# A change to a kernel

A Trainium2 kernel in raw Bass. Each change is traced through the code before it is run; then its result is given, and at the end why.

## The inputs

The reference program's inputs, by name, type and shape:

~~~text
x: float32 [3125, 128]
src: int32 [53125]
dst: int32 [53125]
edge_attr_4: float32 [53125, 4]
edge_type_64: int32 [53125]
L0_gnn_W_w: float32 [128, 128]
L0_gnn_W_b: float32 [128]
L0_gnn_a_w: float32 [4, 64]
L0_gnn_a_b: float32 [4]
L1_gnn_W: float32 [128, 128]
L2_gnn_agg_W: float32 [128, 128]
L2_gnn_agg_b: float32 [128]
L2_gnn_edge_W1: float32 [4, 128]
L2_gnn_edge_b1: float32 [128]
L2_gnn_edge_W2: float32 [128, 1]
L2_gnn_edge_b2: float32 [1]
L2_gnn_upd_W1: float32 [256, 128]
L2_gnn_upd_b1: float32 [128]
L2_gnn_upd_W2: float32 [128, 128]
L2_gnn_upd_b2: float32 [128]
L2_gnn_ln_g: float32 [128]
L2_gnn_ln_b: float32 [128]
L2_gnn_res_W: float32 [128, 128]
L3_gnn_W_self: float32 [128, 128]
L3_gnn_b_self: float32 [128]
L3_gnn_W_msg: float32 [128, 128]
L3_gnn_b_msg: float32 [128]
L3_gnn_rel_emb: float32 [64, 128]
~~~

## The kernel

This version passes the check below. Parts that the changes do not touch are left out, as marked.

~~~python
import concourse.bass as bass
from concourse import mybir
from contextlib import ExitStack
fp32 = mybir.dt.float32
bf16 = mybir.dt.bfloat16
fp32r = mybir.dt.float32r
i32 = mybir.dt.int32
ALU = mybir.AluOpType
ACT = mybir.ActivationFunctionType
AX = mybir.AxisListType.X
P = 128
F = 128
# ... lines 13 to 15 left out
ROW0 = F + H
KW = F + 2 * H
KB = 3
# ... lines 19 to 24 stand in the diff
NREL = 64
BIG = 1.0e30
PAD_DST = 1000000
# ... lines 28 to 31 left out
RBUF = 2
OBUF = 3
ABUF = 6
XBUF = 4
ACH = 5
CBUF = 6
RG = 3
RANK0 = 4096.0
def gnn_kernel(nc, ins, out):
    N = ins["x"].shape[0]
    E = ins["src"].shape[0]
    NB = -(-N // P)
    LASTR = N - (NB - 1) * P
    NN = NB * P
# ... lines 46 to 51 left out
    JN = NB + 1
    NT = NB * JN
    HT = JN // 2
    HW = HT * P
    NU = 2 * NB
    NBATCH = -(-NT // BT)
    BANKS = -(-NB // 4)
# ... lines 59 to 79 left out
    def blocks(i):
        return range(4 * i, min(4 * i + 4, NB))
    def nodes(i):
        return slice(blocks(i)[0], blocks(i)[-1] + 1)
# ... lines 84 to 87 left out
    def width(i):
        return len(blocks(i)) * P
# ... lines 90 to 98 left out
        q = [q for q in range(BANKS) if b in even(q)][0]
        return 4 * q + b - even(q)[0]
    def even_need(i):
# ... lines 102 to 107 stand in the diff
        return range(RG * g, min(RG * g + RG, NB))
    def kgroup(i):
        return range(KB * i, min(KB * i + KB, NB))
    tab = [nc.dram_tensor("tab0", (NN, ROW0), fp32, kind="Internal").ap()]
    tab += [nc.dram_tensor(f"tab{n}", (NN, F), fp32, kind="Internal").ap() for n in (1, 2, 3)]
    ndt = nc.dram_tensor("ndt", (NN, 2 * H), fp32, kind="Internal").ap()
    rows_d = nc.dram_tensor("rows_d", (2, NT * P), bf16, kind="Internal").ap()
    adj_d = nc.dram_tensor("adj_d", (BANKS, P, NB, 4 * P), bf16, kind="Internal").ap()
    crel_d = nc.dram_tensor("crel_d", (BANKS, NREL, 4 * P), fp32, kind="Internal").ap()
    rc_d = nc.dram_tensor("rc_d", (1, NN), fp32, kind="Internal").ap()
    ctx = ExitStack()
    with ctx:
        def sb(name, shape, dt=fp32):
            return ctx.enter_context(nc.sbuf_tensor(name, shape, dt))
        def sem(name):
            return ctx.enter_context(nc.semaphore(name))
# ... lines 124 to 135 left out
        ring = sb("ring", [P, 16640], bf16)
        big = sb("big", [P, 12928])
        X = sb("X", [P, NB, F])
        XT = sb("XT", [P, NN])
        T0 = sb("T0", [P, NB, ROW0])
        bias3 = T0[:, :, 0:F]
        T1_0, RC_0, AG_0, NX_0, BIG_W = 0, 3200, 6400, 9728, 12928
        T1f = big[:, T1_0:T1_0 + NN]
        T1 = T1f.rearrange("p (b f) -> p b f", f=F)
# ... lines 145 to 148 left out
        NX = big[:, NX_0:NX_0 + NN].rearrange("p (b f) -> p b f", f=F)
# ... lines 150 to 174 left out
        OH = ring[:, 0:2 * RG * OHW].rearrange("p (r i c j) -> p r i c j", r=2, i=RG, c=CW)
        CG = CW // 4
        PAIRS = ring[:, 3120:3120 + RG * OHW // 2].rearrange("p (g s j) -> p g s j", s=2, j=JN)
        QUADS = ring[:, 4000:4000 + 2 * RG * CG * JN].rearrange("p (r i g j) -> p r i g j", r=2, i=RG, g=CG)
        Wp = ring[:, 6240:6240 + 2 * PAYS * NBC].rearrange("p (b w c k t) -> p b w c k t", w=2, c=CW, k=3, t=2)
        sb2 = ring[:, 14240:14240 + 2 * RG * CW].rearrange("p (m t) -> p m t", t=2)
        LO = ring[:, 0:2 * P * CW].rearrange("p (r n c) -> p r n c", r=2, c=CW)
        Wk = ring[:, 12240:12240 + 2 * NBC].rearrange("p (b k c) -> p b k c", k=2, c=CW)
        sbm = ring[:, 13240:13240 + NBC].rearrange("p (b c) -> p b c", c=CW)
# ... lines 184 to 189 stand in the diff
        adjf = adjf_r[:, :].rearrange("p (r n) -> p r n", r=XBUF)
        identr = identr_r[:, :]
        crel = ring[:, 9472:9472 + 4 * 4 * P].bitcast(fp32).rearrange("p (r n) -> p r n", r=2)
        crelT = ring[:, 11520:11520 + 4 * CT].bitcast(fp32).rearrange("p (r n) -> p r n", r=2)
        adj3 = ring[:, 0:3 * ACH * 4 * P].rearrange("p (r k n) -> p r k n", r=3, k=ACH)
        crel3 = ring[:, 7680:7680 + 4 * 4 * P].bitcast(fp32).rearrange("p (r n) -> p r n", r=2)
        vo = sb("vo", [P, 3 * BT * (VW + P)])
        vals = vo[:, 0:3 * BT * VW].rearrange("p (r t k) -> p r t k", r=3, t=BT)
        ohd = vo[:, 3 * BT * VW:3 * BT * (VW + P)].rearrange("p (r t k) -> p r t k", r=3, t=BT)
# ... lines 199 to 219 left out
        SLr = sb("SLr", [P, 2, NT], bf16)
        SLd = vo[:, 1700:1700 + JN * BP].bitcast(bf16).rearrange("p (j b t) -> p j b t", j=JN, t=2)
        EWS = sb("EWS", [P, NT])
# ... lines 223 to 233 left out
        iota = sb("iota", [P, P])
# ... lines 235 to 288 left out
        S = sb("S", [4, U, P])
# ... lines 290 to 297 left out
        bself = sb("bself", [P, F])
        bmsg = sb("bmsg", [P, F])
# ... lines 300 to 327 left out
        cnt = sb("cnt", [P, NB])
        rc = sb("rc", [P, NB])
        PS = ctx.enter_context(nc.psum_tensor("PS", [P, 4096], fp32))
        def bank(i):
            return PS[:, 512 * i:512 * (i + 1)]
# ... lines 333 to 396 left out
        row_in = [[sem(f"row_in{k}_{r}") for r in range(RBUF)] for k in range(2)]
        hots_src = sem("hots_src")
        hots_dst = sem("hots_dst")
        gathered_up = sem("gathered_up")
        scattered = sem("scattered")
# ... lines 402 to 404 left out
        vals_ready = sem("vals_ready")
        sums_cp = sem("sums_cp")
        hots_wide = sem("hots_wide")
        cnt_ready = sem("cnt_ready")
# ... lines 409 to 423 left out
        ohs_ready = sem("ohs_ready")
        adj_mm = sem("adj_mm")
        rel_mm = sem("rel_mm")
# ... lines 427 to 439 stand in the diff
        mm2_add = sem("mm2_add")
        silu2 = sem("silu2")
        xr = sem("xr")
# ... lines 443 to 445 left out
        up1 = sem("up1")
        up1_sum = sem("up1_sum")
        up1_act = sem("up1_act")
# ... lines 449 to 456 stand in the diff
        g_tab = sem("g_tab")
        passed = sem("passed")
        g_max = sem("g_max")
# ... lines 460 to 477 left out
        def norm_wait(eng, n, piece=2):
            eng.wait_ge(norm_act, 3 * n - 2 + piece)
            if piece:
                eng.wait_ge(norm_dve, 2 * n - 2 + piece)
        def general_of(eng):
            eng.wait_ge(gen_ready, 1)
            return eng.value_load(gen_i[0:1, 0:1], min_val=0, max_val=1)
# ... lines 485 to 487 left out
            return 2 + NCH * (gen_own(L) + 2 * NB) + (L >= 2)
        def gen_past(L):
# ... lines 490 to 495 stand in the diff
            acts = sum(1 for n in range(s + 1) if on_act(n))
            if acts:
                eng.wait_ge(wide_act, acts)
            if s + 1 - acts:
                eng.wait_ge(wide_dve, s + 1 - acts)
        def chunk_of(s):
            return s // NB * NCK + s % NB // ACH
        def chunk(n):
# ... lines 504 to 510 stand in the diff
        @block.sync
        def _(sp):
# ... lines 513 to 530 left out
            sp.dma_start(X[:, 0:HNB, :], ins["x"][0:HNB * P, :].rearrange("(b p) f -> p b f", p=P)).then_inc(x_in, 16)
            sp.dma_start(X[:, HNB:NB - 1, :], ins["x"][HNB * P:(NB - 1) * P, :].rearrange("(b p) f -> p b f", p=P)).then_inc(x_in, 16)
            sp.dma_start(X[0:LASTR, NB - 1, :], ins["x"][(NB - 1) * P:N, :]).then_inc(x_in, 16)
# ... lines 534 to 546 left out
            def row_load(k, h, sem_, to=rows):
                sp.dma_start(to[:, k, h % RBUF, :], rows_d[k:k + 1, h * HW:(h + 1) * HW].to_broadcast([P, HW])).then_inc(sem_[h % RBUF], 16)
# ... lines 549 to 565 left out
            for h in range(RBUF, NU):
                if h >= 2 * RBUF:
                    sp.wait_ge(hots_src, 2 * (h - RBUF + 1))
                row_load(0, h, row_in[0])
                row_load(1, h, row_in[1])
            general = general_of(sp)
            with sp.If(general == 1):
                sp.dma_start(tab[0].rearrange("(b p) f -> p b f", p=P), T0[:, :, :]).then_inc(g_tab, 16)
                sp.wait_ge(g_nodes, 1)
                sp.dma_start(ndt.rearrange("(b p) f -> p b f", p=P), nodeE).then_inc(g_tab, 16)
# ... lines 576 to 578 left out
            sp.dma_start(rcB, rc_d.to_broadcast([P, NN])).then_inc(rc_out, 16)
            for q in range(BANKS):
                w = even_width(q)
# ... lines 582 to 606 stand in the diff
                    n = q * NCK + i
                    c0, c1 = i * ACH, min(i * ACH + ACH, NB)
                    if n == 3:
                        norm_wait(sp, 3)
# ... lines 611 to 620 stand in the diff
            for piece, (b0_, b1_) in enumerate(PIECES):
                norm_wait(sp, 5, piece)
                b1_ = min(b1_, NB - 1)
                sp.dma_start(out[b0_ * P:b1_ * P, :].rearrange("(b p) f -> p b f", p=P), X[:, b0_:b1_, :]).then_inc(out_done, 16)
            sp.dma_start(out[(NB - 1) * P:N, :], X[0:LASTR, NB - 1, :]).then_inc(out_done, 16)
            sp.wait_ge(out_done, 16 * 4)
        @block.gpsimd
        def _(pool):
            G = nc.gpsimd
            G.iota(iota_i[:, :], pattern=[[1, P]], base=0, channel_multiplier=0).then_inc(iotas, 1)
            G.iota(m16_i[:, :], pattern=[[0, P // 16], [1, 16]], base=0, channel_multiplier=0).then_inc(iotas, 1)
            G.iota(pcol_i[:, :], pattern=[[0, 1]], base=0, channel_multiplier=1).then_inc(iotas, 1)
            G.iota(thr_i[:, :], pattern=[[P, NB]], base=0, channel_multiplier=0).then_inc(iotas, 1)
            pool.wait_ge(consts, 1)
            G.memset(attr[MAIN:P, :], 0.0).then_inc(pool_consts, 1)
            pool.wait_ge(pool_consts, 1)
            G.memset(zeros[:, :], 0.0).then_inc(pool_consts, 1)
            G.memset(onesb[:, :], 1.0).then_inc(pool_consts, 1)
            G.memset(SLc[:, :, :, :], 0.0).then_inc(pool_consts, 1)
            G.memset(attrS[:, :, ATT:ATW], 1.0).then_inc(pool_consts, 1)
            pool.wait_ge(iotas, 4)
            G.tensor_copy(IJ[:, :], iota_i[:, 1:JN + 1]).then_inc(pool_consts, 1)
            G.tensor_copy(IB, iota_i[:, 1:NB + 1].unsqueeze(2).to_broadcast([P, NB, CW])).then_inc(pool_consts, 1)
            pool.wait_ge(base_ready, 1)
            pool.wait_ge(fields_ready, 1)
            for b in range(NB):
                at = pool.value_load(cbi[0:1, b:b + 1], min_val=0, max_val=NCH - CW)
                G.tensor_copy(Wk[:, b, :, :], comb[:, 0:2, bass.ds(at, CW)])
                G.tensor_copy(Wp[:, b, 0, :, :, :], comb[:, 2:5, bass.ds(at, CW)].rearrange("p k c -> p c k").unsqueeze(3).to_broadcast([P, CW, 3, 2])).then_inc(win_cp, 1)
            pool.wait_ge(attr_tr, 4)
            G.tensor_copy(IN, iota_i[:, :].unsqueeze(2).to_broadcast([P, P, CW])).then_inc(pool_consts, 1)
            for h in range(2):
                cs = slice(16 * HALF[h][0], 16 * (HALF[h][-1] + 1))
                pool.wait_ge(ew_act, 3 * h + 2)
                G.tensor_tensor(ewr[:, cs], EW[:, cs], ewp[:, 0, cs], ALU.subtract).then_inc(ew_sub, 1)
                pool.wait_ge(ew_act, 3 * h + 3)
                pool.wait_ge(ew_sub, 2 * h + 1)
                G.tensor_tensor(ewp[:, 2, cs], ewr[:, cs], ewp[:, 1, cs], ALU.subtract).then_inc(ew_sub, 1)
                pool.wait_ge(ew_sub, 2 * h + 2)
                for b in (range(0, EARLY), range(EARLY, NB))[h]:
                    at = pool.value_load(cbi[0:1, b:b + 1], min_val=0, max_val=NCH - CW)
                    G.tensor_copy(Wp[:, b, 1, :, :, :], ewp[:, :, bass.ds(at, CW)].rearrange("p k c -> p c k").unsqueeze(3).to_broadcast([P, CW, 3, 2])).then_inc(win_ew, 1)
            pool.wait_ge(place_done, NB)
            G.memset(vals[:, :, :, ROW0:VW], 1.0).then_inc(ones_col, 1)
            general = general_of(pool)
            def sums_gather(L):
                wide = ROW0 if L == 0 else F
                kind, ago = min(L, 1), max(L - 1, 0) * NCH
                with pool.Fori(0, NCH) as c:
                    pool.wait_ge(g_idxs[kind], c + (ago + 1))
                    pool.sem_inc(passed, 1)
                    G.indirect_dma_start(g_row[:, 0:wide], None, tab[L],
                                         bass.IndirectOffsetOnAxis(ap=g_idx[:, 0:1], axis=0)).then_inc(g_got[kind], 16)
                    if L == 0:
                        G.indirect_dma_start(g_nd, None, ndt,
                                             bass.IndirectOffsetOnAxis(ap=g_dix[:, 0:1], axis=0)).then_inc(g_got[kind], 16)
                    if L == 3:
                        G.indirect_dma_start(g_rel, None, ins["rel_emb"],
                                             bass.IndirectOffsetOnAxis(ap=g_dix[:, 0:1], axis=0)).then_inc(g_got[kind], 16)
            with pool.If(general == 1):
                pool.wait_ge(g_tab, 16)
                with pool.Fori(0, NCH) as c:
                    pool.wait_ge(g_max_i, c + 1)
                    pool.sem_inc(passed, 1)
                    G.indirect_dma_start(g_row, None, tab[0],
                                         bass.IndirectOffsetOnAxis(ap=g_idx[:, 0:1], axis=0)).then_inc(g_max_got, 16)
                pool.wait_ge(g_tab, 32)
# ... lines 688 to 690 left out
                pool.wait_ge(g_self, 1)
                G.tensor_tensor(NX.rearrange("p b (h f) -> p b h f", h=H), T0[:, :, 0:F].rearrange("p b (h f) -> p b h f", h=H),
                                wself[:, :, :].unsqueeze(3).to_broadcast([P, NB, H, FH]), ALU.mult).then_inc(g_self, 1)
# ... lines 694 to 717 stand in the diff
        def turn_steps(n):
            return [m for m in (2 * (n - REST), 2 * (n - REST) + 1) if 0 <= m < BANKS]
        def key_steps(n):
# ... lines 721 to 735 left out
        def xt_wait(eng, n, i):
            if i < HBANK:
                eng.wait_ge(xt_dve, (n - 1) * HBANK + i + 1)
            else:
                eng.wait_ge(xt_act, (n - 1) * (BANKS - HBANK) + i - HBANK + 1)
        @block.scalar
        def _(act):
# ... lines 743 to 840 left out
            def slots_twice(some):
# ... lines 842 to 844 left out
                C.copy(SLr2[:, ts, :], SLr[:, 1, ts].unsqueeze(2).to_broadcast([P, n, 2])).then_inc(pairs_ready, 1)
            def hots_widened(k, turn):
                n = len(batch(k))
                act.wait_ge(hots_dst, turn * NBATCH + k + 1)
                if k >= 3:
                    act.wait_ge(scattered, turn * NT + batch_end(k - 3))
# ... lines 851 to 888 left out
            def sums_copy(b):
                act.wait_ge(scattered, (b + 1) * JN)
                C.copy(SUMS[:, b, :], bank(6 + b % 2)[:, 0:VW]).then_inc(sums_cp, 1)
            for k in range(NBATCH):
                n = len(batch(k))
                act.wait_ge(z_ready, k + 1)
                if k >= 3:
                    act.wait_ge(scattered, batch_end(k - 3))
                C.activation(vals[:, k % 3, 0:n, F:ROW0], lz[:, k % 2, 0:n, :], ACT.Exp, bias=negc[:, 0:1]).then_inc(w_ready, 1)
# ... lines 898 to 906 left out
            general = general_of(act)
# ... lines 908 to 913 left out
            def deviations(n, h):
                s = slice(*((0, HNB), (HNB, NB))[h])
                act.wait_ge(var_ready, 2 * n - 1 + h)
                C.activation(rstd[:, s], mb[:, s], ACT.Sqrt, bias=eps[:, 0:1], scale=1.0 / F).then_inc(std_ready, 1)
# ... lines 918 to 931 left out
            def split(n, src, ready):
                for i in range(BANKS + 1):
                    if i < BANKS:
                        ready(i)
                        C.copy(XP[:, nodes(i), 0, :], src[:, nodes(i), :]).then_inc(xp_top, 1)
                    if i:
                        act.wait_ge(xp_rest, BANKS * n + i)
                        C.copy(XP[:, nodes(i - 1), 1, :], AG[:, cols(i - 1)].rearrange("p (b f) -> p b f", f=F)).then_inc(xp_mid, 1)
            C.copy(SLd, SLc[:, 1, :, :].unsqueeze(3).to_broadcast([P, JN, BP, 2])).then_inc(pairs_ready, 1)
            def round_rows(n, i):
                norm_wait(act, n, piece_of(i))
                C.copy(XH[:, nodes(i), :], X[:, nodes(i), :]).then_inc(xp_top, 1)
# ... lines 944 to 946 left out
            scaled_rows(X, range(0, QNB))
            for i in range(QBANK):
                round_rows(1, i)
            scaled_rows(X, range(QNB, HNB - 4))
# ... lines 951 to 953 left out
            scaled_rows(X, ACT2)
            act.wait_ge(rc_tr, 1)
            C.copy(crow[:, :], bank(7)[0:NB, 0:P]).then_inc(rc_cp, 1)
            def rel_rows(q):
# ... lines 958 to 964 stand in the diff
                for b in range(NB):
                    s = q * NB + b
                    act.wait_ge(adj_mm, s + 1)
                    if s >= XBUF:
# ... lines 969 to 975 stand in the diff
                    if q and b == 4:
                        rel_rows(q - 1)
                act.wait_ge(rel_mm, (q + 1) * NB)
                C.copy(crelT[:, q % 2, 0:w // 2], bank(5 + q % 2)[:, 0:w // 2]).then_inc(crelT_cp, 1)
            rel_rows(BANKS - 1)
            normalise(2, X)
            copy_xt(1)
            for i in range(BANKS):
# ... lines 984 to 999 stand in the diff
            normalise(3, T1)
            normalise(4, X)
# ... lines 1002 to 1004 left out
            for s in range(BANKS * NB):
                if on_act(s):
                    to, raw = to_widen(act, s)
                    C.copy(to, raw).then_inc(wide_act, 1)
            normalise(5, X)
        @block.vector
        def _(dve):
            done = [0]
            V = nc.vector
            def link(instr):
                done[0] += 1
                instr.then_inc(dve_order, 1)
                dve.wait_ge(dve_order, done[0])
            def loose(instr):
                done[0] += 1
                instr.then_inc(dve_order, 1)
                return done[0]
# ... lines 1022 to 1026 left out
            V.memset(X[:, NB - 1, :], 0.0).then_inc(padded, 1)
# ... lines 1028 to 1036 left out
            V.tensor_scalar(edge_f[0:NG, 2, :], edge_f[0:NG, 2, :], 0.0, float(NREL - 1), ALU.max, ALU.min).then_inc(edge_cast, 1)
# ... lines 1038 to 1066 left out
            V.tensor_scalar(comb[:, 4, :], TY[:, :], -float(NREL), None, ALU.add).then_inc(fields_ready, 1)
# ... lines 1068 to 1150 left out
            link(V.tensor_scalar(ov[:, :, :], rank[:, :, :], float(P), None, ALU.is_ge))
            loose(V.scalar_tensor_tensor(lo[:, :, :], ov[:, :, :], -float(P), rank[:, :, :], ALU.mult, ALU.add))
            link(V.tensor_tensor(dg[:, :, :], sbm, IB, ALU.is_equal))
            link(V.scalar_tensor_tensor(jr[:, :, :], dg[:, :, :], float(JN), sbm, ALU.mult, ALU.subtract))
            link(V.tensor_tensor(jr[:, :, :], jr[:, :, :], ov[:, :, :], ALU.mult))
            link(V.tensor_tensor(jr2[:, :, :, :].rearrange("p b c t -> p (b c) t"),
                                 jr[:, :, :].rearrange("p b c -> p (b c)").unsqueeze(2).to_broadcast([P, NBC, 2]),
                                 sbm.rearrange("p b c -> p (b c)").unsqueeze(2).to_broadcast([P, NBC, 2]), ALU.add))
            def slot_weights(b):
                dve.wait_ge(slots_cp, b + 1)
                v = bank(5 + b % 2)[:, 3 * JN:6 * JN].rearrange("p (k j) -> p j k", k=3)
                V.tensor_reduce(EWS[:, b * JN:(b + 1) * JN], v, AX, ALU.add).then_inc(ews_done, 1)
# ... lines 1163 to 1169 stand in the diff
                n = len(batch(k))
                if k >= 3:
                    dve.wait_ge(hots_wide, turn * NBATCH + k - 2)
                t = batch(k)
                dve.wait_ge(pairs_ready, 4 if turn else 1 + (t[-1] >= (NB - 1) * JN))
                V.tensor_tensor(ohb[:, k % 3, 0:n, :].rearrange("p t (h d) -> p t h d", d=2),
                                iotab[:, :].rearrange("p (h d) -> p h d", d=2).unsqueeze(1).to_broadcast([P, n, P // 2, 2]),
                                SLr2[:, t[0]:t[-1] + 1, :].unsqueeze(2).to_broadcast([P, n, P // 2, 2]), ALU.is_equal).then_inc(hots_dst, 1)
            def first_need(h):
                return max(0, (HT * h) // BT - 4)
# ... lines 1180 to 1236 left out
            def gathered(k, c0, c1):
                n = len(batch(k))
                a = -(-n // 3)
                v = PS[:, (k % 3) * 1024:(k % 3) * 1024 + 512 * a].rearrange("p (a m) -> p a m", a=a)
                return v[:, :, 0:GW * min(n, 3)].rearrange("p a (i m) -> p a i m", m=GW)[:, :, :, c0:c1]
# ... lines 1242 to 1261 left out
            def own_group(i, step):
                if step == 0:
                    dve.wait_ge(sums_cp, blocks(i)[-1] + 1)
# ... lines 1265 to 1267 left out
            for k in range(NBATCH):
                n = len(batch(k))
                a = -(-n // 3)
                dve.wait_ge(gathered_up, batch_end(k))
                zk = z[:, k % 2, 0:n, :].rearrange("p (a i) h -> p a i h", a=a)
                V.tensor_reduce(zk, gathered(k, F, F + 4 * H).rearrange("p a i (t h) -> p a i h t", t=4), AX, ALU.add).then_inc(z_step, 1)
# ... lines 1274 to 1283 left out
                V.tensor_tensor(va[:, :, :, 0:F].rearrange("p a i (h f) -> p a i h f", h=H),
                                gathered(k, 0, F).rearrange("p a i (h f) -> p a i h f", h=H),
                                va[:, :, :, F:ROW0].unsqueeze(4).to_broadcast([P, a, n // a, H, FH]), ALU.mult).then_inc(vals_ready, 1)
# ... lines 1287 to 1292 left out
            def sums(L):
                kind, K, past = min(L, 1), gen_own(L), gen_past(L)
# ... lines 1295 to 1306 left out
                dve.wait_ge(g_step[kind], past + 2)
                with dve.Fori(0, NCH) as c:
                    m = dve.snap(c * (K + 2 * NB))
                    if L == 0:
                        V.tensor_scalar(g_dcl, SD[:, 1, bass.ds(c, 1)], float(N - 1), None, ALU.min).then_inc(g_step[kind], 1)
# ... lines 1312 to 1343 left out
            general = general_of(dve)
# ... lines 1345 to 1383 left out
            V.reciprocal(rc[:, :], rc[:, :]).then_inc(cnt_ready, 1)
# ... lines 1385 to 1404 left out
            def normalise(dst, *steps):
# ... lines 1406 to 1420 left out
                def scale(h):
# ... lines 1422 to 1442 left out
            def split(n, src):
                def low(i):
                    dve.wait_ge(xp_mid, BANKS * (n - 1) + i + 1)
                    V.tensor_tensor(XP[:, nodes(i), 2, :], AG[:, cols(i)].rearrange("p (b f) -> p b f", f=F), XP[:, nodes(i), 1, :], ALU.subtract).then_inc(xp_low, 1)
                for i in range(BANKS):
                    dve.wait_ge(xp_top, BANKS * n + i + 1)
                    V.tensor_tensor(AG[:, cols(i)].rearrange("p (b f) -> p b f", f=F), src[:, nodes(i), :], XP[:, nodes(i), 0, :], ALU.subtract).then_inc(xp_rest, 1)
# ... lines 1450 to 1452 left out
            def set_hots(q, j, buf):
# ... lines 1454 to 1460 left out
                V.tensor_tensor(buf[:, 2 * OH1:2 * OH1 + CT].rearrange("p (n b) -> p n b", b=4), IN1[:, P - NREL:P, :],
                                d[:, 2, :].unsqueeze(1).to_broadcast([P, NREL, 4]), ALU.is_equal).then_inc(ohs_ready, 1)
# ... lines 1463 to 1468 left out
            for q in range(BANKS):
                if q >= 2:
                    dve.wait_ge(rel_mm, (q - 1) * NB)
                if q:
                    set_hots(q, NB, ohx[:, q % 2, :])
                for b in range(NB):
                    s = q * NB + b
                    if s >= 3:
                        dve.wait_ge(rel_mm, s - 2)
                    set_hots(q, b, ohs[:, s % 3, :])
                    if q == 0:
                        for i in range(BANKS):
                            if b == min(1 + i, NB - 1):
                                dve.wait_ge(xp_top, i + 1)
                                V.tensor_tensor(XL[:, nodes(i), :], X[:, nodes(i), :], XH[:, nodes(i), :].bitcast(fp32), ALU.subtract).then_inc(xp_rest, 1)
# ... lines 1484 to 1493 left out
            for i in range(BANKS):
                dve.wait_ge(mm2, i + 1)
                V.tensor_tensor(NX[:, nodes(i), :], psum4(i), bagg[:, :].unsqueeze(1).to_broadcast([P, len(blocks(i)), F]), ALU.add).then_inc(mm2_add, 1)
            split(1, T1)
            for i in range(BANKS):
                dve.wait_ge(silu2, i + 1)
                dve.wait_ge(xr, i + 1)
                V.tensor_tensor(NX[:, nodes(i), :], psum4(i), bu2[:, :].unsqueeze(1).to_broadcast([P, len(blocks(i)), F]), ALU.add).then_inc(xr_add, 1)
            loose(V.tensor_tensor(X[:, :, :], X[:, :, :], lnb[:, :].unsqueeze(1).to_broadcast([P, NB, F]), ALU.add))
            def sums_out2(q):
                dve.wait_ge(scattered, NT + JN * (blocks(q)[-1] + 1))
# ... lines 1505 to 1507 left out
            def sums_at(k):
                return [q for q in range(BANKS) if k == (JN * (blocks(q)[-1] + 1) - 1) // BT + 3]
# ... lines 1510 to 1512 left out
            for k in range(NBATCH):
                n = len(batch(k))
                a = -(-n // 3)
                if k:
                    for h in units_at(k):
# ... lines 1518 to 1527 stand in the diff
                if (JN * (blocks(q)[-1] + 1) - 1) // BT + 3 >= NBATCH:
                    sums_out2(q)
            with dve.If(general == 1):
# ... lines 1531 to 1538 left out
            def add_update(i):
                dve.wait_ge(up2, i + 1)
                return loose(V.tensor_tensor(NX[:, nodes(i), :], psum4(i), NX[:, nodes(i), :], ALU.add))
            for i in range(2):
                hidden_sum(i)
            normalise(T1, hidden_ahead, add_update, stats)
            def add_xb(i):
                dve.wait_ge(g_done, i + 1)
                return loose(V.tensor_tensor(NX[:, nodes(i), :], T1[:, nodes(i), :], X[:, nodes(i), :], ALU.add))
            normalise(X, add_xb, stats)
            for i in range(BANKS):
# ... lines 1550 to 1556 stand in the diff
                V.tensor_tensor(NX[:, nodes(i), :], psum4(i), bias3[:, nodes(i), :], ALU.add).then_inc(xr_add, 1)
            def sums_out3(q):
                dve.wait_ge(acc, BANKS + q + 1)
                V.tensor_tensor(AG[:, even_cols(q)], bank(6 + q % 2)[:, 0:even_width(q)], rcB[:, even_cols(q)], ALU.mult).then_inc(ag_ready, 1)
            for s in range(BANKS * NB):
                if not on_act(s):
                    to, raw = to_widen(dve, s)
# ... lines 1564 to 1570 stand in the diff
            settle()
            with dve.If(general == 1):
                sums(3)
            def add_message(i):
                dve.wait_ge(post, BANKS + i + 1)
                return loose(V.tensor_tensor(NX[:, nodes(i), :], psum4(i), NX[:, nodes(i), :], ALU.add))
            normalise(X, add_message, stats)
        @block.tensor
        def _(pe):
# ... lines 1580 to 1627 left out
            def rank_sums(b):
# ... lines 1629 to 1632 left out
                to = bank(5 + b % 3)
# ... lines 1634 to 1687 left out
            def slot_rows(q):
                n = len(blocks(q)) * JN
                pe.wait_ge(slots_cp, blocks(q)[-1] + 1)
# ... lines 1691 to 1695 left out
            def keys(i):
# ... lines 1697 to 1701 left out
                for k, b in enumerate(kgroup(i)):
                    to = bank(i % 4)[:, k * KW:(k + 1) * KW]
# ... lines 1704 to 1753 left out
            def spot(k, i):
                return (k % 3) * 1024 + 512 * (i // 3) + GW * (i % 3)
            def gather0(k):
                if k >= 3:
                    pe.wait_ge(vals_ready, k - 2)
                for i, t in enumerate(batch(k)):
                    h, l = t // HT, t % HT
                    pe.wait_ge(hots_src, 2 * h + 2)
                    to = spot(k, i)
# ... lines 1763 to 1793 left out
            def sums(L):
                kind, K, past = min(L, 1), gen_own(L), gen_past(L)
# ... lines 1796 to 1802 left out
                with pe.Fori(0, NCH) as c, pe.Fori(0, NB) as w:
                    m = pe.snap(c * (K + 2 * NB) + w * 2)
                    pe.wait_ge(g_step[kind], m + (past + K + 3))
# ... lines 1806 to 1809 left out
                pe.wait_ge(g_step[kind], past + gen_total(L))
            general = general_of(pe)
# ... lines 1812 to 1820 left out
            pe.wait_ge(cnt_ready, 1)
            T.transpose(bank(7)[0:NB, 0:P], rc[:, :], ident[:, :]).then_inc(rc_tr, 1)
            def build(s):
                q, b = s // NB, s % NB
                if b == 0:
                    pe.wait_ge(ohs_ready, q * JN + 2)
# ... lines 1827 to 1830 left out
                pe.wait_ge(ohs_ready, q * JN + b + 2)
# ... lines 1832 to 1850 left out
                o.then_inc(rel_mm, 1)
# ... lines 1852 to 1859 left out
            def apply1(s):
# ... lines 1861 to 1867 left out
                to = bank(3 + q % 2)
# ... lines 1869 to 1916 left out
                pe.wait_ge(xr_add, i + 1)
                T.matmul(PS[:, cols(i)], Wu1[:, 0, :], XT[:, cols(i)], start=True, stop=True).then_inc(upx, 1)
            pe.wait_ge(upx_cp, BANKS)
# ... lines 1920 to 1931 stand in the diff
                    o.then_inc(gathered_up, 1)
# ... lines 1933 to 1938 stand in the diff
                    if j == 0 and b % 4 == 0 and q >= 2:
                        pe.wait_ge(ag_ready, 1 * BANKS + q - 1)
                    T.matmul(bank(6 + q % 2)[:, (b % 4) * P:(b % 4 + 1) * P], vals[:, k % 3, i, 0:F], ohd[:, k % 3, i, :],
                             start=j == 0, stop=j == JN - 1).then_inc(scattered, 1)
            gather2(0)
            gather2(1)
            for k in range(NBATCH):
                if k + 2 < NBATCH:
                    gather2(k + 2)
                scatter2(k)
            with pe.If(general == 1):
# ... lines 1950 to 1966 left out
            for q in range(BANKS):
                w = even_width(q)
                to = bank(6 + q % 2)
                if q >= 2:
                    pe.wait_ge(ag_ready, 2 * BANKS + q - 1)
                for b in range(NB):
                    s = q * NB + b
                    widened(pe, s)
# ... lines 1975 to 1981 stand in the diff
            dense(post, lambda i: pe.wait_ge(ag_ready, 2 * BANKS + (even_need(i) if i < 6 else BANKS)), [(AG, WmT[:, :])])
_INS = {'x': 'x', 'src': 'src', 'dst': 'dst', 'attr': 'edge_attr_4', 'typ': 'edge_type_64',
        'W_w': 'L0_gnn_W_w', 'W_b': 'L0_gnn_W_b', 'a_w': 'L0_gnn_a_w', 'a_b': 'L0_gnn_a_b', 'W1': 'L1_gnn_W',
# ... lines 1985 to 2004 left out
~~~

## The check

Each version is built for the chip and then run in the instruction-level simulator with its race detector on. The run must end, and the outputs must be finite and agree with the reference within bounds. A version can fail by a data race, a semaphore race, a deadlock, NaN or inf, wrong values, a read of memory that it has not written, or a refusal by the build. The simulator fills memory that was never written with NaN and refuses most reads of bytes that still belong to an earlier tile.

## Change 1, to the kernel above

~~~diff
--- before.py
+++ after.py
@@ -19,6 +19,8 @@
 VW = ROW0 + 1
 GW = 160
 BT = 6
+FAR = 2
+GBUF = 4
 ATT = 96
 ATK = ATT + 3
 ATW = ATK + 1
@@ -102,6 +104,16 @@
         return 1 + [q for q in range(BANKS) if blocks(i)[-1] in even(q)][0]
     def batch(k):
         return range(BT * k, min(BT * k + BT, NT))
+    def near(k):
+        return batch(k)[:BT - FAR] if len(batch(k)) == BT else batch(k)
+    def far(k):
+        return batch(k)[len(near(k)):]
+    def near_until(t):
+        return sum(1 for k in range(NBATCH) for n in near(k) if n < t)
+    def far_batches(k):
+        return sum(1 for n in range(k + 1) if len(far(n)))
+    def far_uses(k):
+        return sum(1 for n in range(k % 3, k + 1, 3) if len(far(n)))
     def source(t):
         return t % JN if t % JN < NB else t // JN
     def trio(g):
@@ -184,6 +196,8 @@
         IB = ring[:, 13740:13740 + NBC].rearrange("p (b c) -> p b c", c=CW)
         OH1 = 128 * 4
         CT = NREL * 4
+        far_row = ring[:, 3328:3328 + 2 * NT].bitcast(i32)
+        far_sum = ring[:, 4640:4640 + 2 * NT].bitcast(fp32)
         ohs = ring[:, 0:3 * (2 * OH1 + CT)].rearrange("p (r n) -> p r n", r=3)
         ohx = ring[:, 3840:3840 + 2 * (2 * OH1 + CT)].rearrange("p (r n) -> p r n", r=2)
         adj = ring[:, 6400:6400 + ABUF * 4 * P].rearrange("p (r n) -> p r n", r=ABUF)
@@ -427,13 +441,13 @@
         adj_cp = sem("adj_cp")
         adjf_cp = sem("adjf_cp")
         identr_ready = sem("identr_ready")
-        adj_out = [sem(f"adj_out{n}") for n in range(ABUF)]
+        adj_io = [sem(f"adj_io{n}") for n in range(ABUF)]
         applied = sem("applied")
         acc = sem("acc")
         crel_cp = sem("crel_cp")
         crel_tr = sem("crel_tr")
         crelT_cp = sem("crelT_cp")
-        crel_out = [sem(f"crel_out{n}") for n in range(2)]
+        crel_io = [sem(f"crel_io{n}") for n in range(2)]
         ag_ready = sem("ag_ready")
         post = sem("post")
         mm2 = sem("mm2")
@@ -449,8 +463,10 @@
         up2 = sem("up2")
         g_done = sem("g_done")
         bias3_step = sem("bias3_step")
-        adj_in = [sem(f"adj_in{n}") for n in range(CBUF)]
-        crel_in = [sem(f"crel_in{n}") for n in range(2)]
+        rows2_out = sem("rows2_out")
+        far_step = sem("far_step")
+        far_in = [sem(f"far_in{n}") for n in range(3)]
+        far_ready = sem("far_ready")
         wide_act = sem("wide_act")
         wide_dve = sem("wide_dve")
         out_done = sem("out_done")
@@ -490,6 +506,10 @@
             return sum(gen_total(n) for n in range(1, L))
         def batch_end(k):
             return min(BT * (k + 1), NT)
+        def adj_stored(r):
+            return 16 * len(range(r, BANKS * NB, ABUF))
+        def crel_stored(r):
+            return 16 * len(range(r, BANKS, 2))
         def on_act(s):
             return s % 2 == 0
         def widened(eng, s):
@@ -504,7 +524,7 @@
             return adj3[:, n % CBUF, :, :] if n % CBUF < 3 else adj3v[:, n % CBUF - 3, :, :]
         def to_widen(eng, s):
             n = chunk_of(s)
-            eng.wait_ge(adj_in[n % CBUF], 16 * (n // CBUF + 1))
+            eng.wait_ge(adj_io[n % CBUF], adj_stored(n % CBUF) + 16 * (n // CBUF + 1))
             eng.wait_ge(applied, NB * BANKS + max(0, s - XBUF + 1))
             w = even_width(s // NB)
             return adjf[:, s % XBUF, 0:w], chunk(n)[:, s % NB % ACH, 0:w]
@@ -582,25 +602,26 @@
                 for b in range(NB):
                     s = q * NB + b
                     sp.wait_ge(adj_cp, s + 1)
-                    sp.dma_start(adj_d[q][:, b, 0:w], adj[:, s % ABUF, 0:w]).then_inc(adj_out[s % ABUF], 16)
+                    sp.dma_start(adj_d[q][:, b, 0:w], adj[:, s % ABUF, 0:w]).then_inc(adj_io[s % ABUF], 16)
                 sp.wait_ge(crel_cp, q + 1)
-                sp.dma_start(crel_d[q][:, 0:w], crel[0:NREL, q % 2, 0:w]).then_inc(crel_out[q % 2], 16)
+                sp.dma_start(crel_d[q][:, 0:w], crel[0:NREL, q % 2, 0:w]).then_inc(crel_io[q % 2], 16)
             with sp.If(general == 1):
                 norm_wait(sp, 1)
                 sp.dma_start(tab[1].rearrange("(b p) f -> p b f", p=P), X[:, :, :]).then_inc(g_tab, 16)
             for r in range(ABUF):
-                sp.wait_ge(adj_out[r], 16 * len(range(r, BANKS * NB, ABUF)))
+                sp.wait_ge(adj_io[r], adj_stored(r))
             for r in range(2):
-                sp.wait_ge(crel_out[r], 16 * len(range(r, BANKS, 2)))
+                sp.wait_ge(crel_io[r], crel_stored(r))
             sp.wait_ge(applied, BANKS * NB)
-            with sp.If(general == 1):
-                sp.wait_ge(silu2, BANKS)
-                sp.dma_start(tab[2].rearrange("(b p) f -> p b f", p=P), T1).then_inc(g_tab, 16)
             for h in range(NU):
                 if h >= RBUF:
                     sp.wait_ge(hots_src, 2 * NU + h - RBUF + 1)
                 row_load(0, h, row_in[0])
-            sp.wait_ge(gathered_up, 2 * NT)
+                if h == RBUF - 1:
+                    for i in range(BANKS):
+                        sp.wait_ge(silu2, i + 1)
+                        sp.dma_start(tab[2].rearrange("(b p) f -> p b f", p=P)[:, nodes(i), :], T1[:, nodes(i), :]).then_inc(rows2_out, 16)
+            sp.wait_ge(gathered_up, NT + near_until(NT))
             for q in range(BANKS):
                 w = even_width(q)
                 for i in range(NCK):
@@ -611,10 +632,10 @@
                     if n >= CBUF:
                         m = n - CBUF
                         widened(sp, m // NCK * NB + min(m % NCK * ACH + ACH, NB) - 1)
-                    sp.dma_start(chunk(n)[:, 0:c1 - c0, 0:w], adj_d[q][:, c0:c1, 0:w]).then_inc(adj_in[n % CBUF], 16)
+                    sp.dma_start(chunk(n)[:, 0:c1 - c0, 0:w], adj_d[q][:, c0:c1, 0:w]).then_inc(adj_io[n % CBUF], 16)
                 if q >= 2:
                     sp.wait_ge(acc, BANKS + q - 1)
-                sp.dma_start(crel3[0:NREL, q % 2, 0:w], crel_d[q][:, 0:w]).then_inc(crel_in[q % 2], 16)
+                sp.dma_start(crel3[0:NREL, q % 2, 0:w], crel_d[q][:, 0:w]).then_inc(crel_io[q % 2], 16)
             with sp.If(general == 1):
                 norm_wait(sp, 4)
                 sp.dma_start(tab[3].rearrange("(b p) f -> p b f", p=P), X[:, :, :]).then_inc(g_tab, 16)
@@ -694,24 +715,36 @@
             with pool.If(general == 1):
                 pool.wait_ge(g_tab, 48)
                 sums_gather(1)
-            pool.wait_ge(cnt_ready, 1)
-            for i in range(BANKS):
-                s = nodes(i)
-                n = len(blocks(i))
-                pool.wait_ge(gathered_up, NT + NT * (i + 1) // (BANKS + 2))
-                G.tensor_tensor(bias3[:, s, :], cnt[:, s].unsqueeze(2).to_broadcast([P, n, F]),
-                                bmsg[:, :].unsqueeze(1).to_broadcast([P, n, F]), ALU.mult).then_inc(bias3_step, 1)
-                pool.wait_ge(bias3_step, 2 * i + 1)
-                G.tensor_tensor(bias3[:, s, :], bias3[:, s, :], bself[:, :].unsqueeze(1).to_broadcast([P, n, F]), ALU.add).then_inc(bias3_step, 1)
+            pool.wait_ge(rel_mm, BANKS * NB)
+            pool.wait_ge(ohs_ready, BANKS * JN)
+            G.iota(far_row, pattern=[[0, NB], [P, JN]], base=P, channel_multiplier=0).then_inc(far_step, 1)
+            pool.wait_ge(far_step, 1)
+            G.iota(far_row.rearrange("p (b j) -> p b j", j=JN)[:, :, NB], pattern=[[P, NB]], base=P, channel_multiplier=0).then_inc(far_step, 1)
+            pool.wait_ge(far_step, 2)
+            G.tensor_copy(far_sum, far_row).then_inc(far_step, 1)
+            pool.wait_ge(far_step, 3)
+            G.tensor_tensor(far_sum, far_sum, SLr[:, 0, :], ALU.add).then_inc(far_step, 1)
+            pool.wait_ge(far_step, 4)
+            G.tensor_scalar(far_sum, far_sum, float(NN - 1), None, ALU.min).then_inc(far_step, 1)
+            pool.wait_ge(far_step, 5)
+            G.tensor_copy(far_row, far_sum).then_inc(far_step, 1)
+            pool.wait_ge(far_step, 6)
+            pool.wait_ge(rows2_out, 16 * BANKS)
+            for k in range(NBATCH):
+                if len(far(k)):
+                    if k >= 3:
+                        pool.wait_ge(scattered, NT + batch_end(k - 3))
+                    for t in far(k):
+                        G.indirect_dma_start(vals[:, k % 3, t - BT * k, 0:F], None, tab[2],
+                                             bass.IndirectOffsetOnAxis(ap=far_row[:, t:t + 1], axis=0)).then_inc(far_in[k % 3], 16)
             with pool.If(general == 1):
-                pool.wait_ge(g_tab, 64)
                 sums_gather(2)
             for i in range(BANKS):
                 norm_wait(pool, 3, piece_of(i))
                 G.tensor_tensor(T1[:, nodes(i), :], T1[:, nodes(i), :],
                                 lng[:, :].unsqueeze(1).to_broadcast([P, len(blocks(i)), F]), ALU.mult).then_inc(g_done, 1)
             with pool.If(general == 1):
-                pool.wait_ge(g_tab, 80)
+                pool.wait_ge(g_tab, 64)
                 sums_gather(3)
         KEY0 = REST - (-BANKS // 2)
         NSTEP = max(NB + 3, KEY0 + KGROUPS + 2)
@@ -958,7 +991,7 @@
                 w = even_width(q)
                 act.wait_ge(crel_tr, q + 1)
                 if q >= 2:
-                    act.wait_ge(crel_out[q % 2], 16 * (q // 2))
+                    act.wait_ge(crel_io[q % 2], 16 * (q // 2))
                 C.copy(crel[0:NREL, q % 2, 0:w], bank(7)[0:NREL, 0:w]).then_inc(crel_cp, 1)
             for q in range(BANKS):
                 w = even_width(q)
@@ -969,7 +1002,7 @@
                         act.wait_ge(applied, s - XBUF + 1)
                     C.copy(adjf[:, s % XBUF, 0:w], bank(s % 3)[:, 0:w]).then_inc(adjf_cp, 1)
                     if s >= ABUF:
-                        act.wait_ge(adj_out[s % ABUF], 16 * (s // ABUF))
+                        act.wait_ge(adj_io[s % ABUF], 16 * (s // ABUF))
                     C.copy(adj[:, s % ABUF, 0:w], bank(s % 3)[:, 0:w]).then_inc(adj_cp, 1)
                     if q == 0 and b % 2 == 0 and HBANK - 1 + b // 2 < BANKS:
                         round_rows(1, HBANK - 1 + b // 2)
@@ -984,16 +1017,30 @@
                 act.wait_ge(mm2_add, i + 1)
                 C.activation(T1[:, nodes(i), :], NX[:, nodes(i), :], ACT.Silu).then_inc(silu2, 1)
             split(1, T1, lambda i: act.wait_ge(silu2, i + 1))
-            with act.If(general == 1):
-                act.wait_ge(g_tab, 64)
+            act.wait_ge(rows2_out, 16 * BANKS)
             for i in range(BANKS):
                 act.wait_ge(upx, i + 1)
                 act.wait_ge(xp_rest, BANKS + i + 1)
                 C.activation(T1f[:, cols(i)], PS[:, cols(i)], ACT.Identity, bias=bu1[:, 0:1]).then_inc(upx_cp, 1)
             act.wait_ge(upx, BANKS)
             slots_twice(range(0, NB))
+            def far_scaled(k):
+                if len(far(k)):
+                    act.wait_ge(far_in[k % 3], 16 * FAR * far_uses(k))
+                    for t in far(k):
+                        v = vals[:, k % 3, t - BT * k, 0:F]
+                        o = C.activation(v, v, ACT.Copy, scale=EWS[:, t:t + 1])
+                    o.then_inc(far_ready, 1)
+            act.wait_ge(cnt_ready, 1)
             for k in range(NBATCH):
                 hots_widened(k, 1)
+                if k:
+                    far_scaled(k - 1)
+                if k < NB:
+                    o = C.activation(bias3[:, k, :], bmsg[:, :], ACT.Copy, scale=cnt[:, k:k + 1])
+                    if k == NB - 1:
+                        o.then_inc(bias3_step, 1)
+            far_scaled(NBATCH - 1)
             for i in range(BANKS):
                 act.wait_ge(up1_sum, i + 1)
                 C.activation(T1f[:, cols(i)], T1f[:, cols(i)], ACT.Silu).then_inc(up1_act, 1)
@@ -1163,7 +1210,8 @@
             def edge_hots(h, k, turn):
                 dve.wait_ge(row_in[k][h % RBUF], 16 * ((turn * NU + h) // RBUF + 1))
                 if h >= OBUF:
-                    dve.wait_ge(gathered_up, turn * NT + (h - OBUF + 1) * HT)
+                    past = (h - OBUF + 1) * HT
+                    dve.wait_ge(gathered_up, NT + near_until(past) if turn else past)
                 raw = rows0 if turn == 0 and h < RBUF else rows
                 V.tensor_scalar(ohT[:, k, h % OBUF, :], raw[:, k, h % RBUF, :], pcolm[:, 0:1], None, ALU.is_equal).then_inc(hots_src, 1)
             def dst_hots(k, turn):
@@ -1518,10 +1566,11 @@
                         edge_hots(h, 0, 1)
                 if k + 1 < NBATCH:
                     dst_hots(k + 1, 1)
-                dve.wait_ge(gathered_up, NT + batch_end(k))
-                t = batch(k)
-                V.tensor_tensor(vals[:, k % 3, 0:n, 0:F].rearrange("p (a i) f -> p a i f", a=a), gathered(k, 0, F),
-                                EWS[:, t[0]:t[-1] + 1].rearrange("p (a i) -> p a i", a=a).unsqueeze(3).to_broadcast([P, a, n // a, F]), ALU.mult).then_inc(vals_ready, 1)
+                t = near(k)
+                n = len(t)
+                dve.wait_ge(gathered_up, NT + near_until(t[-1] + 1))
+                V.tensor_tensor(vals[:, k % 3, 0:n, 0:F], bank(k % GBUF)[:, 0:n * F].rearrange("p (i f) -> p i f", f=F),
+                                EWS[:, t[0]:t[-1] + 1].unsqueeze(2).to_broadcast([P, n, F]), ALU.mult).then_inc(vals_ready, 1)
                 for q in sums_at(k):
                     sums_out2(q)
             for q in range(BANKS):
@@ -1550,7 +1599,7 @@
                 dve.wait_ge(xp_top, 2 * BANKS + i + 1)
                 V.tensor_tensor(XL3[:, nodes(i), :], X[:, nodes(i), :], XH[:, nodes(i), :].bitcast(fp32), ALU.subtract).then_inc(xp_rest, 1)
             copy_xt(2)
-            dve.wait_ge(bias3_step, 2 * BANKS)
+            dve.wait_ge(bias3_step, 1)
             norm_wait(dve, 4)
             for i in range(BANKS):
                 dve.wait_ge(xr, BANKS + i + 1)
@@ -1564,7 +1613,9 @@
                     V.tensor_copy(to, raw).then_inc(wide_dve, 1)
                 if s == 8:
                     dve.wait_ge(xr_add, 2 * BANKS)
-                    loose(V.tensor_tensor(NX[:, :, :], NX[:, :, :], X[:, :, :], ALU.add))
+                    link(V.tensor_tensor(NX[:, :, :], NX[:, :, :], X[:, :, :], ALU.add))
+                if s == 24:
+                    loose(V.tensor_tensor(NX[:, :, :], NX[:, :, :], bself[:, :].unsqueeze(1).to_broadcast([P, NB, F]), ALU.add))
                 if s >= NB and s % NB == 4:
                     sums_out3(s // NB - 1)
             sums_out3(BANKS - 1)
@@ -1920,12 +1971,12 @@
             pe.wait_ge(xp_low, BANKS)
             pe.wait_ge(xp_mid, BANKS)
             def gather2(k):
-                if k >= 3:
-                    pe.wait_ge(vals_ready, NBATCH + k - 2)
-                for i, t in enumerate(batch(k)):
+                if k >= GBUF:
+                    pe.wait_ge(vals_ready, NBATCH + k - GBUF + 1)
+                for i, t in enumerate(near(k)):
                     h, l = t // HT, t % HT
                     pe.wait_ge(hots_src, 2 * NU + h + 1)
-                    to = spot(k, i)
+                    to = 512 * (k % GBUF) + i * F
                     for part in range(3):
                         o = T.matmul(PS[:, to:to + F], ohT[:, 0, h % OBUF, l * P:(l + 1) * P], XP[:, source(t), part, :],
                                      start=part == 0, stop=part == 2)
@@ -1933,6 +1984,8 @@
             def scatter2(k):
                 pe.wait_ge(hots_wide, NBATCH + k + 1)
                 pe.wait_ge(vals_ready, NBATCH + k + 1)
+                if len(far(k)):
+                    pe.wait_ge(far_ready, far_batches(k))
                 for i, t in enumerate(batch(k)):
                     b, j = t // JN, t % JN
                     q = b // 4
@@ -1975,7 +2028,7 @@
                     for part, xs in enumerate((XH, XL3)):
                         o = T.matmul(to[:, 0:w], xs[:, b, :], adjf[:, s % XBUF, 0:w], start=b == 0 and part == 0, stop=False, skip_group_check=True)
                     o.then_inc(applied, 1)
-                pe.wait_ge(crel_in[q % 2], 16 * (q // 2 + 1))
+                pe.wait_ge(crel_io[q % 2], crel_stored(q % 2) + 16 * (q // 2 + 1))
                 T.matmul(to[:, 0:w], rel[:, :], crel3[0:NREL, q % 2, 0:w], start=False, stop=True, skip_group_check=True).then_inc(acc, 1)
             with pe.If(general == 1):
                 sums(3)
~~~

### Trace

1. Hunks in order.
- Constants `FAR = 2`, `GBUF = 4`; helpers `near`, `far`, `near_until`, `far_batches`, `far_uses`.
- `far_row` (int32) and `far_sum` (fp32) are views of `ring`.
- `adj_out`/`adj_in` merge into `adj_io`, and the crel pair into `crel_io`; waits in `to_widen`, ACT, SP and PE follow. New semaphores: `rows2_out`, `far_step`, `far_in`, `far_ready`.
- SP: `tab[2]` is always stored, by node group; the wait before the chunk loads becomes `NT + near_until(NT)`.
- Pool: bias3 work is removed; index arithmetic and indirect gathers into `vals` are added; the `g_tab` targets shift.
- ACT: waits on `rows2_out`, then `far_scaled` and the bias3 product.
- DVE: `near_until` in `edge_hots`; near-only `vals`; `bself` added at `s == 24`; the `bias3_step` target is 1.
- PE: `gather2` uses four banks and near tiles; `scatter2` waits on `far_ready`.

2. Sizes. `NX_0 - AG_0` is 3328 and `RC_0` is 3200, which fits NN = 3200, so NB = 25 is taken. Then JN = 26, NT = 650, HT = 13, NU = 50, NBATCH = 109, BANKS = 7. Batches 0 to 107 have 4 near and 2 far tiles; batch 108 has tiles 648 and 649, both near. `near_until(650)` = 432 + 2 = 434. Far tiles of batch 106 are 640 and 641; of batch 107, 646 and 647.

3. Merged semaphores. SP waits `adj_io[r]` at `adj_stored(r)` before any chunk load, so the store increments are all in. A load in slot n then waits for that base plus 16 per use, and a slot is reloaded only after `widened(...)` on its old chunk. ABUF and CBUF are both 6, so the indices match. `crel_io` has the same form, with `acc` ahead of reuse. Each target is reachable only by the intended DMA; these close.

4. `g_tab`. The conditional stores are now tab0, ndt, tab1 and tab3, giving 16, 32, 48, 64. Pool waits 48 for L = 1 and 64 for L = 3. For L = 2 it has already waited `rows2_out` at 112, the full count of seven DMAs. Closed.

5. T1. `tab[2]` reads T1 after `silu2` i + 1, and ACT overwrites `T1f` only after `act.wait_ge(rows2_out, 16 * BANKS)`. The SP store sits at h = 1, before any `hots_src` wait of that loop, so no cycle forms there.

6. Creation of `far_row`. It covers ring elements 3328 to 4628, and `far_sum` covers 4640 to 5940. `ohs` ends at 3840 and `ohx` spans 3840 to 6400, so both views sit on old one-hots. Pool waits `rel_mm` 175 and `ohs_ready` 182. The Trainium skill's TensorE page says matmuls complete in program order, so the last `rel_mm` covers the earlier reads. The Pool chain is linked by `far_step` 1 to 6. Values reach at most about 3328 before the clamp to 3199; the encoding of `SLr` is in left-out lines.

7. `vals` reuse. Pool for batch k waits `scattered` at `NT + batch_end(k - 3)`, so slot k % 3 is free. For k = 0 to 2 the wait on `rel_mm` covers the layer-0 scatters. Two DMAs raise `far_in` by 32; `16 * FAR * far_uses(k)` is the full count and the next pair in that slot follows the scatter. ACT scales in place and increments `far_ready` on the last instruction of its in-order queue. SLd overlaps part of `vals`, but its readers precede `ohs_ready` 182.

8. PSUM. Near tiles take 4 x 128 fp32 = one bank, banks 0 to 3; scatter uses 6 and 7. `gather2(k)` waits `vals_ready` 109 + k - 3, which is the DVE read of batch k - 4 in the same bank. At k = 4 the target is 110, batch 0. Closed.

9. Deadlock? For k = 3, ACT `hots_widened(3, 1)` needs scatter of batch 0, which needs `far_ready` 1, made by `far_scaled(0)` in ACT trip 1. Pool's far(3) needs the same scatter. For the last full batch, 107, `far_scaled(107)` runs in trip 108, whose `hots_widened` needs scatter 105 and thus far_ready 106, from `far_scaled(105)` in trip 106. No cycle.

10. Counts on `gathered_up`. `o.then_inc(gathered_up, 1)` runs per near tile, so layer 2 ends at 650 + 434 = 1084, matching the SP wait. The DVE wait for h = 3 is `near_until(13)` = 4 + 4 + 1 = 9 above NT, the tiles below 13. Correct.

11. End of `far_row`'s life. Who overwrites it? `adj3 = ring[:, 0:3 * ACH * 4 * P]` covers elements 0 to 7680; chunk slot 1 is 2560 to 5120. SP's load `chunk(n)[:, 0:c1 - c0, 0:w]` for n = 1 writes five rows of width w. Tile 646's index lies at 3328 + 1292 = 4620, which is row 4 (2560 + 2048 = 4608), columns 12 and 13. Tile 640's lies at 4608, columns 0 and 1 of that row. Both lie in the written region for any w of at least 14, and even blocks are 128 wide.

12. Is that load ordered after the far gathers? Between the SP wait for 1084 and chunk 1 there is only `if n == 3: norm_wait(sp, 3)`, which skips n = 0, 1, 2, and `if n >= CBUF`, which skips them as well. So the order must come through `gathered_up`.

PE trip 106 issues `gather2(108)` before `scatter2(106)`. The last near gather therefore follows scatter 105, which needs far_ready 106, covering far batches 0 to 105. `gather2(108)` itself waits only for `vals_ready` of batch 104 and for `hots_src`. `vals_ready` concerns the DVE near products, and `hots_src` concerns one-hots; neither depends on far batch 106 or 107.

13. The other side. Pool issues far(106) after the scatter of batch 103 and far(107) after that of batch 104, with `ap=far_row[:, t:t + 1]`. Nothing makes SP wait on `far_ready`, `far_in`, or scatter 106 or 107. The old 2 * NT wait was enough for the old ring readers, but the new index reader outlives the near gathers. The chunk 1 write and Pool's index reads for tiles 640, 641, 646 and 647 are unordered. Could shared DMA hardware order them? The Trainium skill's DMA page says only the completion semaphore orders dependent DMAs, so it does not.

14. Remaining places. ACT bias3 writes wait `cnt_ready`, and the single `bias3_step` sits on the last of 25 products on one queue. DVE links the X addition before the later `bself` addition. ACT's far reads use DVE's EWS, written in layer 0. The earlier readers of T0 are in part left out. No earlier certain failure shows.

15. Forecast: the unordered pair at ring elements 4608 to 4624, SP's chunk 1 DMA against Pool's last indirect gathers, is the fault met first. An early overwrite would also hand the gather bf16 bits as row numbers, an out-of-range index, but the missing order exists on every schedule and a race report is the likely first failure.

Verdict before the run: it fails with a data race (chance of passing: 14 in 100).

### Result

The version failed with a data race.

~~~text
RaceCondition: Single-core race (core 0)
WRITE(ring) without proper synchronization with prior op READ(ring) that updates far_in1 to 1136, but this WRITE only waited on far_in1 >= 1120. The current op is SDMA packets on HWDGE queue of SP (qSPDynamicHW) engines 0,1,2,3,4,5,6,7,8,9,10,11,12,13,14,15 (#381 on engine 0).
Prior Instruction I-2729 :  PL DMACopy out=[dt.float32@vo_set+1330:[[4698, 128], [1, 128]]] in=[dt.float32@tab2_set:[[128, 3200], [1, 128]], dt.int32@ring_set+2304:[[8320, 128], [1, 1]], R[Pool_last_index_2727]] queue=qPoolDynamic mode=Copy oob_is_err=True cce_op=AluOpType.bypass single_packet=False ant_dge_precooked=False  update:S[far_in1]+=16
Current Instruction I-770 :  SP DMACopy out=[dt.bfloat16@ring_set+2560:[[16640, 128], [1, 2560]]] in=[dt.bfloat16@adj_d_set+2560:[[12800, 128], [1, 2560]]] queue=qSPDynamicHW mode=Copy oob_is_err=True cce_op=AluOpType.bypass single_packet=False ant_dge_precooked=True  update:S[adj_io1]+=16
~~~

## Trying a fix

Steps 11 to 13 found it: I-2729 reads int32 ring+2304 (element 4608, tile 640), raising `far_in1` to 1136; I-770 is chunk 1's load, ordered only past 1120. SP needs `far_ready` 108, which ACT raises after the full `far_in` counts, 1152 on `far_in1`.

~~~diff
--- before.py
+++ after.py
@@ -623,4 +623,5 @@
                         sp.dma_start(tab[2].rearrange("(b p) f -> p b f", p=P)[:, nodes(i), :], T1[:, nodes(i), :]).then_inc(rows2_out, 16)
             sp.wait_ge(gathered_up, NT + near_until(NT))
+            sp.wait_ge(far_ready, far_batches(NBATCH - 1))
             for q in range(BANKS):
                 w = even_width(q)
~~~

ACT raises `far_ready` 108 times, the last after batch 107's gathers, so every read of `far_row` precedes the chunk loads. Nothing on that path waits for a chunk, so no cycle forms, and the target equals the final count. The remaining risk is a fault after this point that the race hid, most likely DVE's new read of `bself` at `s == 24`, whose load wait is not printed. That lowers the odds moderately. Chance of passing: 78 in 100.

The patched version passed the check.

The run confirms that the added wait removes the race and that the risk named for `bself` did not show; the patched version was not run on a chip. The patch cures the fault and keeps every part of the change. It holds back chunk 0 too, whose elements 0 to 2560 miss `far_row`, so that overlap with the last gathers is given up. The wait could stand just before the n = 1 load instead; that was not run.

## Why change 1 failed

The rule is on the Trainium skill's DMA page: what orders a DMA after another that may run on other engines or queues is a wait that rests on the earlier one's completion semaphore. Here the gathers are on Pool's queue and the load is on SP's. In the passing kernel `far_row` did not exist, so the wait on `gathered_up` had no index reader to cover. A run on a chip could go wrong too (not tried): adjacency bits are read as row numbers, if the load lands first.

The trace in hindsight. The forecast was right, and steps 11 to 13 decided it. Step 3 misnames a waiter: the load does not wait for the base plus 16 per use; its reader does, in `to_widen`. Step 13 puts the rule too widely: within one queue of one DMA engine a later packet's write does come after an earlier packet's read. Its conclusion holds, because the two DMAs here are on different queues. Step 6's "at most about 3328" rests on the left-out `SLr` encoding, and step 7's claim about `SLd` readers rests on left-out lines. The patched version passed with the other changes in place, including the `adj_io` merge and the `bias3` move, so the check finds no fault in them.

To carry over. When some tiles of a batch move to a second producer with its own index table, check that every reuse of the table's memory is ordered after the last reads by that producer, not only after the work on the tiles that stayed.
